# A change to a kernel

A Trainium2 kernel in raw Bass. Each change is traced through the code before it is run; then its result is given, and at the end why.

## The inputs

From the reference program:

~~~python
kernel_name = 'mk_flamingo_gated_d2_seqx_r4_e16a57'
~~~

The reference program's inputs, by name, type and shape:

~~~text
x: float32 [4, 1024, 256]
ctx_1024: float32 [4, 64, 256]
mask_Bx1x1xS2_bf1: bool [4, 1, 1, 64]
g_xattn: float32 [2]
g_ffn: float32 [2]
L0_xattn_Wq: float32 [256, 256]
L0_xattn_Wk: float32 [256, 256]
L0_xattn_Wv: float32 [256, 256]
L0_xattn_Wo: float32 [256, 256]
L0_ffn_input_ids: int32 [2, 128]
L0_ffn_gate_w: float32 [16, 256]
L0_ffn_gate_b: float32 [16]
L0_ffn_w13: float32 [16, 256, 256]
L0_ffn_w2: float32 [16, 256, 128]
L0_ffn_w13_s: float32 [256, 256]
L0_ffn_w2_s: float32 [256, 128]
L1_xattn_Wq: float32 [256, 256]
L1_xattn_Wkv: float32 [256, 512]
L1_xattn_Wout: float32 [256, 256]
L1_xattn_bout: float32 [256]
L1_ffn_weight: float32 [256, 256]
L1_ffn_ln_gamma: float32 [256]
L1_ffn_ln_beta: float32 [256]
~~~

## The kernel

This version passes the check below. Parts that the changes do not touch are left out, as marked.

~~~python
from contextlib import ExitStack
import concourse.bass as bass
from concourse import mybir
import numpy as np
ACT = mybir.ActivationFunctionType
ALU = mybir.AluOpType
AX = mybir.AxisListType
F32, F16, BF16 = mybir.dt.float32, mybir.dt.float16, mybir.dt.bfloat16
U8, U32 = mybir.dt.uint8, mybir.dt.uint32
RADD = bass.bass_isa.ReduceOp.add
RMAX = bass.bass_isa.ReduceOp.max
P = 128
B, L, D = 4, 1024, 256
CTX = 64
H, DH = 16, 16
KH = D // P
NT = B * L // P
CH = 512
TC = CH // P
E = 16
NE = E + 1
# ... lines 22 to 24 left out
WS = 64.0
# ... lines 26 to 30 left out
PARTS = 3
# ... lines 32 to 41 left out
class Ring:
# ... lines 43 to 49 left out
    def bank(self, name):
        return self.first + self.names.index(name) % RING
    def full(self, c, name):
        return c * len(self.names) + self.full_before + self.names.index(name) + 1
# ... lines 54 to 57 left out
    def free(self, c, name):
# ... lines 59 to 67 left out
class Order:
    def __init__(self, eng, sem, base):
        self.eng, self.sem, self.base, self.n = eng, sem, base, 0
    def mark(self, ins):
        self.n += 1
        ins.then_inc(self.sem, 1)
    def wait(self):
        self.eng.wait_ge(self.sem, self.base + self.n)
    def hold(self, tick):
        hold(self.eng, self.sem, self.base + self.n, tick)
def flamingo(nc, x, ctxT, mask, g_xattn, g_ffn, wqT0, wkT0, wvT0, woT0, gwT, gb, w13T, w2T, w13sT, w2sT,
# ... lines 79 to 82 left out
    with ExitStack() as ctx:
        def sb(name, shape, dt):
            return ctx.enter_context(nc.sbuf_tensor(name, shape, dt))
        ps = ctx.enter_context(nc.psum_tensor("ps", [P, 8, 512], F32))
        x_sb = sb("x_sb", [P, NT, D], F32)
        region0 = sb("region0", [P, NT * D], F32)
# ... lines 89 to 92 left out
        def view(region, name, shape, dt):
            size = 1
            for s in shape[1:]:
                size *= s
            words = size * mybir.dt.size(dt) // 4
            off = at.get(region.name, 0)
            at[region.name] = off + words
            assert off + words <= region.shape[1], (name, off + words)
            v = region[0:shape[0], off:off + words]
            if dt != F32:
                v = v.bitcast(dt)
            if len(shape) > 2:
                names = "abcd"[:len(shape) - 1]
                v = v.rearrange(f"p ({' '.join(names)}) -> p {' '.join(names)}",
                                **dict(zip(names[1:], shape[2:])))
            return v
# ... lines 109 to 113 left out
        identb = sb("identb", [P, P], BF16)
# ... lines 115 to 127 left out
        LN_MARKS = 2
        def ln_vector(eng, order, c, eps, s_var, s_rstd, s_xn, free=None):
            for j in range(TC):
                ins = eng.bn_stats(stats[:, j, :], tile_of(c * TC + j))
            order.mark(ins)
            order.hold(s_tick)
            for j in range(TC):
                ins = eng.bn_aggr(mv[:, j, :], stats[:, j, :])
            order.mark(ins)
            order.wait()
            eng.tensor_scalar(ve[:], mv[:, :, 1], eps, None, ALU.add).then_inc(s_var, 1)
            eng.wait_ge(s_rstd, c + 1)
            if free:
                eng.wait_ge(*free)
            for j in range(TC):
                eng.tensor_scalar(xn[:, j, :], tile_of(c * TC + j), mv[:, j, 0:1], rstd[:, j:j + 1],
                                  ALU.subtract, ALU.mult).then_inc(s_xn, 1)
# ... lines 145 to 147 left out
        class Pe:
# ... lines 149 to 151 left out
            def slot(self, name):
                return ps[:, self.ring.bank(name), :]
# ... lines 154 to 159 left out
            def full(self, ins):
                ins.then_inc(self.full_sem, 1)
# ... lines 162 to 170 left out
        def credit(ins, sem, n=1):
            ins.then_inc(sem, n)
# ... lines 173 to 177 left out
        w13h = view(region2, "w13h", [P, NE, KH * D], F16)
        w13l = view(region2, "w13l", [P, NE, KH * D], F16)
        w2h = view(region2, "w2h", [P, NE, D], F16)
        w2l = view(region2, "w2l", [P, NE, D], F16)
# ... lines 182 to 187 left out
        kT_sb = view(small, "kT", [P, KH, B * CTX], F32)
        bd = view(small, "bd", [P, 8], F32)
        mrow = view(small, "mrow", [P, B * CTX // 4], F32).bitcast(U8)
# ... lines 191 to 203 stand in the diff
                for dst, src in ((ctxT_sb, ctxT), (wkT_sb, wkT0), (wvT_sb, wvT0), (wqT_sb, wqT0), (woT_sb, woT0),
# ... lines 205 to 218 stand in the diff
                act.dma_start(tg[:, 0:2], g_xattn.partition_broadcast(P)).then_inc(s_gate, 16)
                act.dma_start(tg[:, 2:4], g_ffn.partition_broadcast(P)).then_inc(s_gate, 16)
# ... lines 221 to 225 left out
                for c in range(2 * B):
                    act.dma_start(x_sb[:, c * TC:(c + 1) * TC, :],
# ... lines 228 to 237 stand in the diff
                nc.gpsimd.memset(ident[:], 0.0).then_inc(s_pself, 1)
                nc.gpsimd.memset(identb[:], 0.0).then_inc(s_pself, 1)
# ... lines 240 to 253 left out
            def _(pe):
                pe.wait_ge(s_in, 7 * 16)
                for m in range(KH):
                    for kh in range(KH):
                        ins = nc.tensor.matmul(ps[:, m, 0:B * CTX], wkT_sb[:, kh, m * P:(m + 1) * P],
                                               ctxT_sb[:, kh, :], start=kh == 0, stop=kh == KH - 1)
                    ins.then_inc(s_kT, 1)
                for b in range(B):
                    for dup in range(2):
                        for kh in range(KH):
                            ins = nc.tensor.matmul(ps[64 * dup:64 * dup + CTX, 2 + b, 0:D],
                                                   ctxT_sb[:, kh, b * CTX:(b + 1) * CTX], wvT_sb[:, kh, :],
                                                   start=kh == 0, stop=kh == KH - 1)
                    ins.then_inc(s_v, 1)
            @block.vector
            def _(dve):
# ... lines 270 to 286 left out
                for m in range(KH):
                    for j in range(8):
                        nc.vector.tensor_scalar(kbd[:, m, :, j * CTX:(j + 1) * CTX],
                                                kT_sb[:, m, :].rearrange("p (b k) -> p b k", b=B),
                                                bd[:, j:j + 1], None, ALU.mult)
                dve.wait_ge(s_v, B)
                for b in range(B):
                    for dup in range(2):
                        r = slice(64 * dup, 64 * dup + CTX)
# ... lines 296 to 308 stand in the diff
        oT = view(small, "oT", [P, KH, CH], F32)
# ... lines 310 to 313 left out
        junk = view(small, "junk", [P, 4], F32)
        with ExitStack() as sc:
            def sem(name):
                return sc.enter_context(nc.semaphore("a_" + name))
# ... lines 318 to 321 left out
            ring = Ring(queries + rest, before=(4, 4, 0))
            ring_last = Ring(rest, before=(4 + (CHUNKS - 1) * 16, 4 + (CHUNKS - 1) * OF_ACT, (CHUNKS - 1) * OF_DVE))
            s_full, s_act, s_dve = sem("bank_full"), sem("act_moved"), sem("dve_moved")
# ... lines 325 to 331 stand in the diff
                        body(b * 2 + h, h, b, b + h, True)
                body(CHUNKS - 2, 0, B - 1, B - 1, False)
            @block.gpsimd
            def _(pool):
                def normalise(c):
                    for j in range(TC):
                        pool.wait_ge(s_rsum, c * TC + j + 1)
                        pr = prob[:, j, :].rearrange("p (h k) -> p h k", k=CTX)
                        nc.gpsimd.tensor_tensor(pr, pr, rsum[:, j, :].unsqueeze(2).to_broadcast([P, H, CTX]),
                                                ALU.mult).then_inc(s_prob, 1)
                def body(c, h, b, b_next, more):
                    if h == 0:
                        pool.wait_ge(s_act, c * OF_ACT + 4 + CREDIT)
                        nc.gpsimd.tensor_copy(vcur[:], vbd[:, bass.ds(b, 1), :].rearrange("p a n -> p (a n)")).then_inc(s_vcur, 1)
                    if more:
                        ln_pool(nc.gpsimd, c + 2, s_var, s_rstd)
                    normalise(c + 1)
                ln_pool(nc.gpsimd, 0, s_var, s_rstd)
                ln_pool(nc.gpsimd, 1, s_var, s_rstd)
                normalise(0)
                chunks(pool, body)
# ... lines 353 to 358 stand in the diff
                def move_queries(rg, c):
# ... lines 360 to 363 left out
                def exp(c, j):
                    act.wait_ge(s_shift, c * TC + j + 1 + 2)
                    nc.scalar.activation(prob[:, j, :], prob[:, j, :], ACT.Exp, scale=SCALE).then_inc(s_exp, 1)
# ... lines 367 to 369 left out
                def move_outputs(rg, c):
                    for k in range(KH):
# ... lines 372 to 377 stand in the diff
                    for j in range(1, TC):
                        exp(c + 1, j)
# ... lines 380 to 392 stand in the diff
                    dve.wait_ge(s_scores, c * TC + j + 1)
                    order.mark(nc.vector.tensor_reduce(nmx[:, j, :], s3, AX.X, ALU.max, negate=True))
# ... lines 395 to 418 left out
                FIRST, EACH = 2 * LN_MARKS + 2 * TC, LN_MARKS + 2 * TC
                def body(c, h, b, b_next, more):
# ... lines 421 to 433 stand in the diff
                sems = (s_full, s_act, s_dve)
                pe_first, pe, pe_last = (Pe(nc.tensor, rg, sems) for rg in (ring_first, ring, ring_last))
                def queries_of(pe, period, c):
                    for kh in range(KH):
                        pe.wait_free(period, f"x{kh}")
                        for j in range(TC):
                            if kh == 0:
                                eng.wait_ge(s_xn, c * TC + j + 1)
# ... lines 442 to 520 left out
        cT = view(region1, "cT", [P, 2 * CH], BF16)
# ... lines 522 to 536 left out
        chosen = view(small, "chosen", [P, E], F32)
        comb = view(small, "comb", [P, E], F32)
        crest = view(small, "crest", [P, E], F32)
        csum = view(small, "csum", [P, 2], F32)
        cparts = view(small, "cparts", [P, PARTS * E], BF16)
        junk = view(small, "junk", [P, 4], F32)
        CB = 2
        xT_ps = ps[:, 3, 0:D].rearrange("p (k n) -> p k n", k=KH)
        lg_ps = ps[:, 3, D:D + E]
        ct_ps = ps[0:PARTS * E, 3, D + 2 * E:D + 2 * E + P // 2].bitcast(BF16)
        with ExitStack() as sc:
            def sem(name):
                return sc.enter_context(nc.semaphore("e_" + name))
            s_in, s_const, s_gw = sem("in"), sem("const"), sem("gate_weights")
            s_var, s_rstd, s_xn, s_xT, s_xh, s_xl = sem("var"), sem("rstd"), sem("xn"), sem("xT"), sem("xh"), sem("xl")
            s_lg, s_nlg, s_exp, s_cp = sem("logits"), sem("neg_logits"), sem("exp"), sem("cparts")
            s_ct, s_cT, s_front = sem("comb_transposed"), sem("cT"), sem("front_self")
            s_gu, s_silu, s_t, s_h, s_self = sem("gate_up"), sem("silu"), sem("t"), sem("h"), sem("self")
            s_y, s_yread = sem("y"), sem("y_read")
            FRONT, CHOOSE = 17, 7
            block = sc.enter_context(nc.Block())
            CHUNKS = 2 * B
            PER = NE // TC
# ... lines 560 to 567 stand in the diff
            @block.sync
            def _(sp):
                sp.dma_start(gw_sb[:], gwT.rearrange("(k p) n -> p k n", p=P)).then_inc(s_in, 16)
                sp.dma_start(gbb[:], gb.partition_broadcast(P)).then_inc(s_in, 16)
                sp.wait_ge(s_in, 32)
            @block.gpsimd
            def _(pool):
# ... lines 575 to 580 left out
                for part in range(PARTS):
                    pool.wait_ge(s_const, 3 + part)
                    nc.gpsimd.affine_select(out=selE[:], in_=selE[:], compare_op=ALU.not_equal, fill=1.0, base=-E * part,
                                            pattern=[[-1, E], [0, P]], channel_multiplier=1).then_inc(s_const, 1)
                with pool.Fori(0, NT) as f:
                    pool.wait_ge(s_var, f + 1)
                    nc.gpsimd.tensor_tensor(rstd[:, 0:1], ve[:, 0:1], half[:, 0:1], ALU.pow).then_inc(s_rstd, 1)
                    pool.wait_ge(s_nlg, f + 1)
                    nc.gpsimd.tensor_tensor(eg[:], euler[:], nlg[:], ALU.pow).then_inc(s_exp, 1)
            @block.scalar
            def _(act):
                act.wait_ge(s_const, 6)
                credit(nc.scalar.activation(junk[:, 1:2], half[:, 0:1], ACT.Copy), s_cT, 1)
                def high(f):
                    act.wait_ge(s_xT, f + 1)
                    nc.scalar.activation(xh[:, :, slot(f)], xT_ps, ACT.Copy).then_inc(s_xh, 1)
                def move_comb(f):
                    act.wait_ge(s_ct, f + 1)
                    nc.scalar.activation(cT[0:PARTS * E, slot(f)], ct_ps, ACT.Copy).then_inc(s_cT, 1)
# ... lines 600 to 608 stand in the diff
                        f, k = (c + 1) * TC + t, PER * t + 1
                        silu(c, k, 1)
                        if route:
                            high(f)
# ... lines 613 to 618 left out
            def _(dve):
                credit(nc.vector.memset(junk[:, 3:4], 0.0), s_yread, 1)
                credit(nc.vector.memset(junk[:, 2:3], 0.0), s_t, 1)
                dve.wait_ge(s_in, 32)
                dve.wait_ge(s_const, 6)
                nc.vector.tensor_scalar(gwh[:], gw_sb[:], WS, None, ALU.mult).then_inc(s_gw, 1)
                dve.wait_ge(s_gw, 1)
                nc.vector.scalar_tensor_tensor(out=gwl[:], in0=gw_sb[:], scalar=WS, in1=gwh[:], op0=ALU.mult,
                                               op1=ALU.subtract).then_inc(s_gw, 1)
                def norm(f):
                    order = Order(dve, s_front, f * FRONT)
                    order.mark(nc.vector.bn_stats(stats[:, 0, :], tile_of(f)))
                    order.hold(s_tick)
                    order.mark(nc.vector.bn_aggr(mv[:, 0, :], stats[:, 0, :]))
                    order.wait()
                    nc.vector.tensor_scalar(ve[:, 0:1], mv[:, 0, 1:2], 1e-5, None, ALU.add).then_inc(s_var, 1)
                    dve.wait_ge(s_rstd, f + 1)
                    nc.vector.tensor_scalar(xn[:, 0, :], tile_of(f), mv[:, 0, 0:1], rstd[:, 0:1],
                                            ALU.subtract, ALU.mult).then_inc(s_xn, 1)
                def low(f):
                    dve.wait_ge(s_xh, f + 1)
                    nc.vector.tensor_tensor(xl[:, :, slot(f)], xT_ps, xh[:, :, slot(f)], ALU.subtract).then_inc(s_xl, 1)
                def negate(f):
                    dve.wait_ge(s_lg, f + 1)
                    nc.vector.tensor_scalar(nlg[:], lg_ps, -1.0 / WS, None, ALU.mult).then_inc(s_nlg, 1)
                def choose(f):
                    order = Order(dve, s_front, f * FRONT + 2)
                    def step(ins):
                        order.mark(ins)
                        order.wait()
                    dve.wait_ge(s_exp, f + 1)
                    step(nc.vector.tensor_scalar(e1[:], eg[:], 1.0, None, ALU.add))
# ... lines 651 to 656 left out
                    step(nc.vector.tensor_copy(idxf[:], idx[:]))
                    step(nc.vector.tensor_tensor(eq[:], iota[:].unsqueeze(1).to_broadcast([P, TOPK, E]),
                                                 idxf[:, 0:TOPK].unsqueeze(2).to_broadcast([P, TOPK, E]), ALU.is_equal))
                    assert order.n == CHOOSE, order.n
                def weigh(f):
                    order = Order(dve, s_front, f * FRONT + 2 + CHOOSE)
                    def step(ins):
                        order.mark(ins)
                        order.wait()
                    step(nc.vector.tensor_reduce(chosen[:], eq[:].rearrange("p r e -> p e r"), AX.X, ALU.add))
                    step(nc.vector.tensor_tensor(comb[:], chosen[:], sg[:], ALU.mult))
                    step(nc.vector.tensor_reduce(csum[:, 0:1], comb[:], AX.X, ALU.add))
                    step(nc.vector.reciprocal(csum[:, 1:2], csum[:, 0:1]))
                    step(nc.vector.tensor_scalar(comb[:], comb[:], csum[:, 1:2], ROUTE_SCALE, ALU.mult, ALU.mult))
                    step(nc.vector.tensor_copy(cparts[:, 0:E], comb[:]))
                    step(nc.vector.tensor_tensor(crest[:], comb[:], cparts[:, 0:E], ALU.subtract))
                    step(nc.vector.tensor_copy(cparts[:, E:2 * E], crest[:]))
                    nc.vector.tensor_tensor(cparts[:, 2 * E:3 * E], crest[:], cparts[:, E:2 * E],
                                            ALU.subtract).then_inc(s_cp, 1)
                    assert order.n + 2 + CHOOSE == FRONT, order.n
                def hidden(c, k, par):
                    order = Order(dve, s_self, (c * NE + k) * 2)
                    dve.wait_ge(s_silu, c * NE + k + 1)
                    t = s_buf[:, par, :]
                    if not (isinstance(k, int) and k == 0):
                        t = t_buf[:, par, :]
                        nc.vector.tensor_tensor(t, ps[:, CB, :], s_buf[:, par, :], ALU.mult).then_inc(s_t, 1)
                        dve.wait_ge(s_t, c * E + k + 1)
                    order.mark(nc.vector.scalar_tensor_tensor(out=h_buf[:, par, :], in0=ps[:, 5 + 2 * par, :],
                                                              scalar=1.0 / WS, in1=t, op0=ALU.mult, op1=ALU.mult))
                    order.wait()
# ... lines 688 to 699 stand in the diff
                        f, k = (c + 1) * TC + t, PER * t + 1
                        for i, beside in enumerate(((norm,), (low, negate), (choose,), (weigh,))):
# ... lines 702 to 705 left out
                    xt = x_sb[:, bass.ds(c * TC, TC), :].rearrange("p t d -> p (t d)")
                    nc.vector.scalar_tensor_tensor(out=xt, in0=ps[:, 0:2, :].rearrange("p a n -> p (a n)"), scalar=tgw[:, 0:1],
                                                   in1=xt, op0=ALU.mult, op1=ALU.add).then_inc(s_yread, 1)
                chunks(dve, tile, chunk)
            @block.tensor
            def _(pe):
# ... lines 712 to 718 stand in the diff
                    ins.then_inc(s_xT, 1)
                def logits(f):
                    pe.wait_ge(s_xl, f + 1)
                    n = 0
                    for kh in range(KH):
                        for xt, wt in ((xh, gwh), (xh, gwl), (xl, gwh)):
                            ins = nc.tensor.matmul(lg_ps, xt[:, kh, slot(f)], wt[:, kh, :], start=n == 0, stop=n == 5)
                            n += 1
                    ins.then_inc(s_lg, 1)
                def comb_transposed(f):
                    hold(pe, s_cp, f + 1, s_tick)
                    nc.tensor.transpose(ct_ps, cparts[:], identb[:]).then_inc(s_ct, 1)
                def gate_up(c, k, par):
                    def w(t, kh, half_):
                        return t[:, bass.ds(k, 1), kh * D + half_ * P:kh * D + half_ * P + P].rearrange("p a n -> p (a n)")
                    cols = bass.ds((c % 2) * CH, CH)
                    for half_ in range(2):
                        o = ps[:, 4 + 2 * par + half_, :]
# ... lines 737 to 741 left out
                    if not (isinstance(k, int) and k == 0):
                        pe.wait_ge(s_t, c * E + k)
# ... lines 744 to 746 left out
                def down(c, k, par, last=False):
                    pe.wait_ge(s_h, c * NE + k + 1)
                    for j in range(TC):
                        o = ps[:, j // 2, (j % 2) * D:(j % 2 + 1) * D]
                        for n, (ht, wt) in enumerate(((hh, w2h), (hh, w2l), (hl, w2h))):
                            ins = nc.tensor.matmul(o, ht[:, par, j * P:(j + 1) * P],
                                                   wt[:, bass.ds(k, 1), :].rearrange("p a n -> p (a n)"),
# ... lines 754 to 763 stand in the diff
                    pe.wait_ge(s_yread, c + 1)
                    for a in range(2):
                        nc.tensor.matmul(ps[:, a, :], onesb[:], zeros[:], start=True, stop=False, skip_group_check=True)
                    with pe.Fori(0, TC) as t:
                        f, k = (c + 1) * TC + t, PER * t + 1
                        for i in range(PER):
                            gate_up(c, k + i, (1 + i) % 2)
                            if i == 1 and route:
# ... lines 772 to 777 stand in the diff
                    down(c, E, 0, last=True).then_inc(s_y, 1)
                chunks(pe, tile, chunk)
        reset(region1, region2, small)
        qp = view(region1, "qp", [P, PARTS, KH, L], BF16)
        kp = view(region1, "kp", [P, PARTS, KH, KEYS], BF16)
# ... lines 783 to 789 left out
        junk = view(small, "junk", [P, 4], F32)
        KCH = ((0, CH), (CH, CH), (2 * CH, CTX))
        VT = ((0, 2), (2, 2), (4, 2), (6, 1), (7, 1), (8, 1))
        with ExitStack() as sc:
            def sem(name):
                return sc.enter_context(nc.semaphore("r_" + name))
            QN = [f"q{m}{h}" for h in range(2) for m in range(KH)]
            KN = [f"k{m}{n}" for n in range(3) for m in range(KH)]
            ring = Ring([(f"x{k}{h}", "act") for h in range(2) for k in range(KH)] + [(n, "dve") for n in QN + KN] +
                        [(f"v{n}", "act") for n in range(len(VT))])
            N_ACT, N_SPLIT = 4 + len(VT), len(QN + KN)
            s_full, s_act, s_dve = sem("bank_full"), sem("act_moved"), sem("dve_moved")
            s_var, s_rstd, s_xn = sem("var"), sem("rstd"), sem("xn")
            s_in, s_ctx, s_const, s_self = sem("in"), sem("ctx"), sem("const"), sem("self")
            s_high, s_parts, s_stored = sem("high"), sem("parts"), sem("stored")
            SELF = 2 * LN_MARKS + N_SPLIT
            STORES = 2 * 2 * PARTS + NG
            block = sc.enter_context(nc.Block())
# ... lines 808 to 828 left out
            def _(pool):
                credit(nc.gpsimd.memset(junk[:, 0:1], 0.0), s_stored, 1)
                nc.gpsimd.memset(vs[:, KT - 1], 0.0).then_inc(s_const, 1)
                pool.wait_ge(s_const, 1)
                nc.gpsimd.memset(vs[:, :, :, DH:32], 1.0).then_inc(s_const, 1)
                with pool.Fori(0, 2 * B) as c:
                    ln_pool(nc.gpsimd, c, s_var, s_rstd)
            @block.scalar
            def _(act):
                credit(nc.scalar.activation(junk[:, 1:2], half[:, 0:1], ACT.Copy), s_act, CREDIT)
                act.wait_ge(s_const, 2)
                with act.Fori(0, B) as b:
# ... lines 841 to 846 left out
                    for name in QN + KN:
                        m, n = int(name[1]), int(name[2])
                        off, size = KCH[n]
                        act.wait_ge(s_full, ring.full(b, name))
                        nc.scalar.activation((qp if name[0] == "q" else kp)[:, 0, m, off:off + size],
                                             ps[:, ring.bank(name), 0:size], ACT.Copy).then_inc(s_high, 1)
                    for n, (t0, nt) in enumerate(VT):
                        rows = P if t0 < KT - 1 else KEYS - (KT - 1) * P
                        act.wait_ge(s_full, ring.full(b, f"v{n}"))
                        nc.scalar.activation(vs[0:rows, t0:t0 + nt, :, 0:DH],
                                             ps[0:rows, ring.bank(f"v{n}"), 0:nt * D].rearrange("p (t h d) -> p t h d", t=nt, d=DH),
                                             ACT.Copy).then_inc(s_act, 1)
# ... lines 859 to 869 stand in the diff
                        parts = (qp if name[0] == "q" else kp)[:, :, m, off:off + size]
                        dve.wait_ge(s_high, b * N_SPLIT + i + 1)
                        nc.vector.tensor_tensor(rest[:, i % 2, 0:size], ps[:, ring.bank(name), 0:size], parts[:, 0],
                                                ALU.subtract).then_inc(s_dve, 1)
                        dve.wait_ge(s_dve, ring.moved(b, name)[1])
                        order.mark(nc.vector.tensor_copy(parts[:, 1], rest[:, i % 2, 0:size]))
# ... lines 876 to 882 stand in the diff
                eng.wait_ge(s_in, 3 * 16)
                with eng.Fori(0, B) as b:
                    for h in range(2):
                        for k in range(KH):
                            name = f"x{k}{h}"
                            pe.wait_free(b, name)
                            for j in range(TC):
                                if k == 0:
                                    eng.wait_ge(s_xn, (b * 2 + h) * TC + j + 1)
# ... lines 892 to 931 left out
        mparts = view(small, "mparts", [P, L // P, PARTS * G], BF16)
        rc = view(small, "rc", [P, 2, TC * G], F32)
        junk = view(small, "junk", [P, 4], F32)
# ... lines 935 to 941 stand in the diff
            if n * G <= CH:
# ... lines 943 to 989 left out
        with ExitStack() as sc:
            def sem(name):
                return sc.enter_context(nc.semaphore("c_" + name))
            s_load = [sem(f"load{i}") for i in range(NBUF)]
            s_const, s_self = sem("const"), sem("self")
            s_sfull, s_sread = sem("s_full"), sem("s_read")
# ... lines 996 to 998 left out
            SELF = 6
            block = sc.enter_context(nc.Block())
# ... lines 1001 to 1008 left out
            def _(sp):
                def load(v, buf):
                    for slot in range(6):
                        r = slice(slot * DH, (slot + 1) * DH)
                        for dst, dram, part in ((qa, q_parts, Q_SLOTS[slot]), (ka, k_parts, K_SLOTS[slot])):
                            src = dram.rearrange("b k a c r n -> (b k a) c r n")[bass.ds(v, 1), part]
                            sp.dma_start(dst[r, buf], src.rearrange("x (h d) n -> d (x h) n", d=DH)).then_inc(s_load[buf], 16)
                    sp.dma_start(vg[:, buf], v_parts[bass.ds(v, 1)].rearrange("x p n -> p (x n)")).then_inc(s_load[buf], 16)
# ... lines 1017 to 1059 left out
            def _(act):
# ... lines 1061 to 1065 left out
                def body(u, r, i):
                    for n, (k, h0) in enumerate(t_list):
# ... lines 1068 to 1075 left out
                        if nq > CH // 2:
                            src, dst = ps[0:rows, b0:b0 + 2, 0:nq], pT[0:rows, k % 2, h0:h0 + 2, 0:nq]
                        else:
                            src = ps[0:rows, b0:b0 + 2, :].rearrange("p a (h n) -> p (a h) n", h=2)[:, :, 0:nq]
                            dst = pT[0:rows, k % 2, :, 0:nq]
# ... lines 1081 to 1084 left out
            def _(dve):
                credit(nc.vector.memset(junk[:, 2:3], 0.0), s_sread, FREE)
                nc.vector.memset(ka[STACK:MR], 1.0).then_inc(s_const, 1)
                def consume(base, marks, items, u, first=N_FIRST):
                    order = Order(dve, s_self, marks)
                    n = 0
                    for kind, i in items:
                        if kind not in RINGED:
                            continue
                        bank = ps[:, S_BANKS[(n + first) % FREE], :]
# ... lines 1095 to 1131 left out
            def _(pe):
                def run(items, base, u, buf, third, nxt, first=N_FIRST):
                    n = 0
                    for kind, i in items:
                        if kind in RINGED:
                            bank = ps[:, S_BANKS[(n + first) % FREE], :]
# ... lines 1138 to 1211 left out
        junk = view(small, "junk", [P, 4], F32)
        with ExitStack() as sc:
            def sem(name):
                return sc.enter_context(nc.semaphore("o_" + name))
# ... lines 1216 to 1219 left out
            ring = Ring(products(0) + products(1), before=(4, 2, 2))
            ring_last = Ring(products(0) + [("y0", "act"), ("y1", "act")], previous=["dve", "dve", "act", "act"],
                             before=(4 + (B - 1) * 12, 2 + (B - 1) * 8, 2 + (B - 1) * 4))
            s_full, s_act, s_dve = sem("bank_full"), sem("act_moved"), sem("dve_moved")
            s_var, s_rstd, s_xn = sem("var"), sem("rstd"), sem("xn")
            s_self, s_onc = sem("self"), sem("onc")
            block = sc.enter_context(nc.Block())
# ... lines 1227 to 1232 left out
            def _(pool):
                with pool.Fori(0, CHUNKS) as c:
                    ln_pool(nc.gpsimd, c, s_var, s_rstd)
            @block.scalar
            def _(act):
# ... lines 1238 to 1245 left out
                def move_x(rg, period, names, c):
                    for k, name in enumerate(names):
                        act.wait_ge(s_full, rg.full(period, name))
                        nc.scalar.activation(xgT[:, k, bass.ds(c * CH, CH)], ps[:, rg.bank(name), :], ACT.Identity,
                                             scale=gambet[:, 0, k:k + 1], bias=gambet[:, 1, k:k + 1]).then_inc(s_act, 1)
# ... lines 1251 to 1261 left out
            def _(dve):
# ... lines 1263 to 1276 left out
                def body(rg, period, h, c, more):
                    add(rg, period, h, c + 1)
                    ln_vector(nc.vector, Order(dve, s_self, (c + 1) * LN_MARKS), c + 1, 1e-3, s_var, s_rstd, s_xn,
                              free=(s_full, rg.full(period, f"x1{h}")))
# ... lines 1281 to 1304 left out
                def transposes(rg, period, names, c):
                    pe = sides[rg]
                    for k, name in enumerate(names):
                        pe.wait_free(period, name)
                        for j in range(TC):
                            if k == 0:
                                eng.wait_ge(s_xn, c * TC + j + 1)
                            ins = nc.tensor.transpose(pe.slot(name)[:, j * P:(j + 1) * P], xn[:, j, k * P:(k + 1) * P], ident[:])
                        pe.full(ins)
# ... lines 1314 to 1322 left out
        with ExitStack() as sc:
            def sem(name):
                return sc.enter_context(nc.semaphore("f_" + name))
# ... lines 1326 to 1329 left out
            def _(pool):
                pool.wait_ge(s_part, 1)
                nc.gpsimd.partition_all_reduce(sc1[:, 2:3], sc1[:, 0:1], P, RMAX).then_inc(s_all, 1)
                nc.gpsimd.partition_all_reduce(sc1[:, 3:4], sc1[:, 1:2], P, RADD).then_inc(s_all, 1)
# ... lines 1334 to 1376 left out
            def _(pe):
                pe.wait_ge(s_part, 2)
                with pe.Fori(0, B) as b:
                    for h in range(2):
                        c = b * 2 + h
                        pe.wait_ge(s_xq, c + 1)
                        for j in range(TC):
                            for kh in range(KH):
                                ins = nc.tensor.matmul(ps[:, 2 * h + j // 2, (j % 2) * D:(j % 2 + 1) * D],
                                                       xq[:, h, kh, j * P:(j + 1) * P], wf_sb[:, kh, :],
                                                       start=kh == 0, stop=kh == KH - 1)
                        ins.then_inc(s_y, 1)
            @block.sync
            def _(sp):
                with sp.Fori(0, 2 * B) as c:
                    sp.wait_ge(s_added, c + 1)
                    sp.dma_start(out[bass.ds(c * CH, CH), :].rearrange("(t p) d -> p t d", p=P),
                                 x_sb[:, bass.ds(c * TC, TC), :]).then_inc(s_out, 16)
                sp.wait_ge(s_out, 2 * B * 16)
# ... lines 1396 to 1402 left out
    ins = {
        "x": a["x"].reshape(B * L, D),
        "ctxT": t(a["ctx_1024"].reshape(B * CTX, D)),
        "mask": a["mask_Bx1x1xS2_bf1"].reshape(B, CTX).view(np.uint8),
        "g_xattn": a["g_xattn"], "g_ffn": a["g_ffn"],
        "wqT0": t(a["L0_xattn_Wq"]), "wkT0": t(a["L0_xattn_Wk"]), "wvT0": t(a["L0_xattn_Wv"]), "woT0": t(a["L0_xattn_Wo"]),
# ... lines 1409 to 1424 left out
~~~

## The check

Each version is built for the chip and then run in the instruction-level simulator with its race detector on. The run must end, and the outputs must be finite and agree with the reference within bounds. A version can fail by a data race, a semaphore race, a deadlock, NaN or inf, wrong values, a read of memory that it has not written, or a refusal by the build. The simulator fills memory that was never written with NaN and refuses most reads of bytes that still belong to an earlier tile.

## Change 1, to the kernel above

~~~diff
--- before.py
+++ after.py
@@ -191,13 +191,14 @@
         mneg = view(small, "mneg", [P, B * CTX], F32)
         maskb = sb("maskb", [P, B, 512], BF16)
         onesb = sb("onesb", [P, P], BF16)
-        stage = view(region0, "stage", [P, 2, 3 * D], F32)
+        STAGES = 4
+        stage = view(region0, "stage", [P, STAGES + 1, 3 * D], F32)
         with ExitStack() as sc:
             def sem(name):
                 return sc.enter_context(nc.semaphore("p_" + name))
             s_in, s_x, s_gate, s_out = sem("in"), sem("x"), sem("gate"), sem("out")
             s_const, s_self, s_pself = sem("const"), sem("self"), sem("pself")
-            s_kT, s_v, s_stage, s_staged, s_hi = sem("kT"), sem("v"), [sem("stage0"), sem("stage1")], sem("staged"), sem("hi")
+            s_kT, s_v = sem("kT"), sem("v")
             block = sc.enter_context(nc.Block())
             @block.sync
             def _(sp):
@@ -205,14 +206,6 @@
                                  (wf_sb[:], wf)):
                     sp.dma_start(dst, src.rearrange("(k p) n -> p k n", p=P)).then_inc(s_in, 16)
                 sp.dma_start(mrow[0:1, :], mask.rearrange("b s -> (b s)").unsqueeze(0)).then_inc(s_in, 16)
-                for k in range(NE):
-                    if k >= 2:
-                        sp.wait_ge(s_staged, k - 1)
-                    w13 = w13sT if k == 0 else w13T[:, k - 1, :]
-                    w2 = w2sT if k == 0 else w2T[:, k - 1, :]
-                    sp.dma_start(stage[:, k % 2, 0:2 * D].rearrange("p (k n) -> p k n", k=KH),
-                                 w13.rearrange("(k p) n -> p k n", p=P)).then_inc(s_stage[k % 2], 16)
-                    sp.dma_start(stage[:, k % 2, 2 * D:3 * D], w2).then_inc(s_stage[k % 2], 16)
                 sp.wait_ge(s_in, 7 * 16)
             @block.scalar
             def _(act):
@@ -228,10 +221,6 @@
                                   x[c * CH:(c + 1) * CH, :].rearrange("(t p) d -> p t d", p=P)).then_inc(s_x, 16)
                 act.wait_ge(s_gate, 5 * 16)
                 nc.scalar.activation(tg[:], tg[:], ACT.Tanh).then_inc(s_gate, 1)
-                for k in range(NE):
-                    act.wait_ge(s_stage[k % 2], 32 * (k // 2 + 1))
-                    nc.scalar.activation(w13h[:, k, :], stage[:, k % 2, 0:2 * D], ACT.Copy, scale=WS)
-                    nc.scalar.activation(w2h[:, k, :], stage[:, k % 2, 2 * D:3 * D], ACT.Copy, scale=WS).then_inc(s_hi, 1)
                 act.wait_ge(s_x, 2 * B * 16)
             @block.gpsimd
             def _(pool):
@@ -296,13 +285,6 @@
                         nc.vector.tensor_copy(
                             vbd[r, b, :].rearrange("p (a c) -> p a c", c=32)[:, :, dup * DH:(dup + 1) * DH],
                             ps[r, 2 + b, 0:D].rearrange("p (a c) -> p a c", c=32)[:, :, dup * DH:(dup + 1) * DH])
-                for k in range(NE):
-                    dve.wait_ge(s_hi, k + 1)
-                    nc.vector.scalar_tensor_tensor(out=w13l[:, k, :], in0=stage[:, k % 2, 0:2 * D], scalar=WS,
-                                                   in1=w13h[:, k, :], op0=ALU.mult, op1=ALU.subtract)
-                    nc.vector.scalar_tensor_tensor(out=w2l[:, k, :], in0=stage[:, k % 2, 2 * D:3 * D], scalar=WS,
-                                                   in1=w2h[:, k, :], op0=ALU.mult,
-                                                   op1=ALU.subtract).then_inc(s_staged, 1)
         at["small"] = small_base
         xnT = view(small, "xnT", [P, KH, CH], F32)
         qT = view(small, "qT", [P, KH, CH], F32)
@@ -325,7 +307,26 @@
             s_var, s_rstd, s_xn = sem("var"), sem("rstd"), sem("xn")
             s_scores, s_shift, s_exp, s_rsum, s_prob = (sem("scores"), sem("shifted"), sem("exp"), sem("rsum"), sem("prob"))
             s_self, s_vcur = sem("self"), sem("vcur")
+            s_stage, s_high, s_staged = [sem(f"stage{i}") for i in range(STAGES + 1)], sem("high"), sem("staged")
             block = sc.enter_context(nc.Block())
+            def experts_beside(h, b):
+                return [(b * STAGES + 2 * h + i + 1, 2 * h + i, b + 1) for i in range(2)]
+            SHARED = (0, STAGES, 1)
+            def packed(t, k):
+                return t[:, bass.ds(k, 1), :].rearrange("p a n -> p (a n)")
+            @block.sync
+            def _(sp):
+                def load(at_, w13, w2):
+                    sp.dma_start(stage[:, at_, 0:2 * D].rearrange("p (k n) -> p k n", k=KH),
+                                 w13.rearrange("(k p) n -> p k n", p=P)).then_inc(s_stage[at_], 16)
+                    sp.dma_start(stage[:, at_, 2 * D:3 * D], w2).then_inc(s_stage[at_], 16)
+                load(STAGES, w13sT, w2sT)
+                with sp.Fori(0, E // STAGES) as b:
+                    for at_ in range(STAGES):
+                        e = b * STAGES + at_
+                        sp.wait_ge(s_staged, e + 1)
+                        load(at_, w13T[:, bass.ds(e, 1), :].rearrange("p a n -> p (a n)"),
+                             w2T[:, bass.ds(e, 1), :].rearrange("p a n -> p (a n)"))
             def chunks(eng, body):
                 with eng.Fori(0, B - 1) as b:
                     for h in range(2):
@@ -353,6 +354,10 @@
             @block.scalar
             def _(act):
                 credit(nc.scalar.activation(junk[:, 1:2], half[:, 0:1], ACT.Copy), s_act, CREDIT)
+                def high(k, at_, n):
+                    act.wait_ge(s_stage[at_], n * 32)
+                    nc.scalar.activation(packed(w13h, k), stage[:, at_, 0:2 * D], ACT.Copy, scale=WS)
+                    nc.scalar.activation(packed(w2h, k), stage[:, at_, 2 * D:3 * D], ACT.Copy, scale=WS).then_inc(s_high, 1)
                 def move(rg, c, name, dst):
                     act.wait_ge(s_full, rg.full(c, name))
                     nc.scalar.activation(dst, ps[:, rg.bank(name), :], ACT.Copy).then_inc(s_act, 1)
@@ -372,6 +377,8 @@
                         move(rg, c, f"oT{k}", oT[:, k, :])
                 def body(c, h, b, b_next, more):
                     move_queries(ring, c)
+                    for expert in experts_beside(h, b):
+                        high(*expert)
                     move_probs(ring, c)
                     exp(c + 1, 0)
                     move_outputs(ring, c)
@@ -380,13 +387,26 @@
                 move_queries(ring_first, 0)
                 for j in range(TC):
                     exp(0, j)
+                high(*SHARED)
                 chunks(act, body)
+                for expert in experts_beside(1, B - 1):
+                    high(*expert)
                 move_probs(ring_last, 0)
                 move_outputs(ring_last, 0)
             @block.vector
             def _(dve):
                 credit(nc.vector.memset(junk[:, 2:3], 0.0), s_dve, CREDIT)
                 credit(nc.vector.memset(junk[:, 3:4], 0.0), s_shift, 2)
+                credit(nc.vector.memset(junk[:, 0:1], 0.0), s_staged, STAGES)
+                def low(k, signal=True):
+                    at_ = k[1]
+                    dve.wait_ge(s_high, k[0] + 1)
+                    nc.vector.scalar_tensor_tensor(out=packed(w13l, k[0]), in0=stage[:, at_, 0:2 * D], scalar=WS,
+                                                   in1=packed(w13h, k[0]), op0=ALU.mult, op1=ALU.subtract)
+                    ins = nc.vector.scalar_tensor_tensor(out=packed(w2l, k[0]), in0=stage[:, at_, 2 * D:3 * D], scalar=WS,
+                                                         in1=packed(w2h, k[0]), op0=ALU.mult, op1=ALU.subtract)
+                    if signal:
+                        ins.then_inc(s_staged, 1)
                 def shift(c, j, order):
                     bank = 2 * (j % 2)
                     s3 = ps[:, bank:bank + 2, :].rearrange("p a (h k) -> p (a h) k", k=CTX)
@@ -421,13 +441,18 @@
                     order = Order(dve, s_self, c * EACH + FIRST)
                     if more:
                         ln_vector(nc.vector, order, c + 2, 1e-5, s_var, s_rstd, s_xn, free=(s_full, ring.full(c, "x1")))
+                    for expert in experts_beside(h, b):
+                        low(expert)
                     softmax(c + 1, order, lambda: add(ring, c, c))
                 order = Order(dve, s_self, 0)
                 ln_vector(nc.vector, order, 0, 1e-5, s_var, s_rstd, s_xn)
                 ln_vector(nc.vector, order, 1, 1e-5, s_var, s_rstd, s_xn, free=(s_full, ring_first.full(0, "x1")))
                 softmax(0, order, lambda: None)
                 assert order.n == FIRST
+                low(SHARED, signal=False)
                 chunks(dve, body)
+                for expert in experts_beside(1, B - 1):
+                    low(expert)
                 add(ring_last, 0, CHUNKS - 1)
             @block.tensor
             def _(eng):
@@ -560,8 +585,10 @@
             def slot(f):
                 return bass.ds((f % (2 * TC)) * P, P)
             def chunks(eng, tile, chunk):
-                with eng.Fori(0, TC) as t:
-                    tile(t)
+                tile(0, True, False)
+                with eng.Fori(1, TC) as t:
+                    tile(t, True, True)
+                tile(TC, False, True)
                 with eng.Fori(0, CHUNKS - 1) as c:
                     chunk(c, True)
                 chunk(CHUNKS - 1, False)
@@ -600,9 +627,11 @@
                 def silu(c, k, par):
                     act.wait_ge(s_gu, c * NE + k + 1)
                     nc.scalar.activation(s_buf[:, par, :], ps[:, 4 + 2 * par, :], ACT.Silu, scale=1.0 / WS).then_inc(s_silu, 1)
-                def tile(f):
-                    high(f)
-                    move_comb(f)
+                def tile(f, begins, finishes):
+                    if begins:
+                        high(f)
+                    if finishes:
+                        move_comb(f - 1)
                 def chunk(c, route):
                     silu(c, 0, 0)
                     with act.Fori(0, TC) as t:
@@ -688,12 +717,15 @@
                     order.mark(nc.vector.tensor_copy(hh[:, par, :], h_buf[:, par, :]))
                     order.wait()
                     nc.vector.tensor_tensor(hl[:, par, :], h_buf[:, par, :], hh[:, par, :], ALU.subtract).then_inc(s_h, 1)
-                def tile(f):
-                    norm(f)
-                    low(f)
-                    negate(f)
-                    choose(f)
-                    weigh(f)
+                def tile(f, begins, finishes):
+                    if begins:
+                        norm(f)
+                    if finishes:
+                        choose(f - 1)
+                        weigh(f - 1)
+                    if begins:
+                        low(f)
+                        negate(f)
                 def chunk(c, route):
                     hidden(c, 0, 0)
                     with dve.Fori(0, TC) as t:
@@ -712,7 +744,6 @@
                 pe.wait_ge(s_gw, 2)
                 pe.wait_ge(s_const, 6)
                 def transposes(f):
-                    pe.wait_ge(s_cT, f + 1)
                     pe.wait_ge(s_xn, f + 1)
                     for kh in range(KH):
                         ins = nc.tensor.transpose(xT_ps[:, kh, :], xn[:, 0, kh * P:(kh + 1) * P], ident[:])
@@ -754,10 +785,13 @@
                                                    start=False, stop=last and n == 2 and j % 2 == 1,
                                                    skip_group_check=True)
                     return ins
-                def tile(f):
-                    transposes(f)
-                    logits(f)
-                    comb_transposed(f)
+                def tile(f, begins, finishes):
+                    if begins:
+                        transposes(f)
+                    if finishes:
+                        comb_transposed(f - 1)
+                    if begins:
+                        logits(f)
                 def chunk(c, route):
                     pe.wait_ge(s_cT, (c + 1) * TC + 1)
                     gate_up(c, 0, 0)
@@ -772,6 +806,7 @@
                                 logits(f)
                             down(c, k + i - 1, i % 2)
                             if i == 0 and route:
+                                pe.wait_ge(s_cT, f + 1)
                                 transposes(f)
                             if i == PER - 1 and route:
                                 comb_transposed(f)
@@ -859,11 +894,11 @@
             @block.vector
             def _(dve):
                 credit(nc.vector.memset(junk[:, 2:3], 0.0), s_dve, CREDIT)
-                with dve.Fori(0, B) as b:
-                    order = Order(dve, s_self, b * SELF)
-                    for h in range(2):
-                        ln_vector(nc.vector, order, b * 2 + h, 1e-5, s_var, s_rstd, s_xn,
-                                  free=(s_full, ring.full(b, "x10")) if h else None)
+                def batch(b, more):
+                    order = Order(dve, s_self, b * SELF + LN_MARKS)
+                    ln_vector(nc.vector, order, b * 2 + 1, 1e-5, s_var, s_rstd, s_xn, free=(s_full, ring.full(b, "x10")))
+                    if more:
+                        ln_vector(nc.vector, order, b * 2 + 2, 1e-5, s_var, s_rstd, s_xn, free=(s_full, ring.full(b, "x11")))
                     for i, name in enumerate(QN + KN):
                         m, n = int(name[1]), int(name[2])
                         off, size = KCH[n]
@@ -876,7 +911,11 @@
                         order.wait()
                         nc.vector.tensor_tensor(parts[:, 2], rest[:, i % 2, 0:size], parts[:, 1],
                                                 ALU.subtract).then_inc(s_parts, 1)
-                    assert order.n == SELF
+                    assert not more or order.n == SELF
+                ln_vector(nc.vector, Order(dve, s_self, 0), 0, 1e-5, s_var, s_rstd, s_xn)
+                with dve.Fori(0, B - 1) as b:
+                    batch(b, True)
+                batch(B - 1, False)
             @block.tensor
             def _(eng):
                 pe = Pe(nc.tensor, ring, (s_full, s_act, s_dve))
@@ -935,7 +974,7 @@
         S_BANKS, O_BANK = (0, 1, 6), 7
         FREE = len(S_BANKS)
         MR = STACK + PARTS
-        S_SHARE, MT_SHARE = 0.84, 0.88
+        S_SHARE, MT_SHARE = 0.86, 0.94
         s_list = []
         for qt in range(L // P):
             n = CTX + qt * P
~~~

### Trace

1. The diff, hunk by hunk.
- Set-up block: `stage` in region0 grows from 2 to 5 slots of 768 words. The expert loads, the high copies and the low subtractions leave the `p_` block, with `s_stage`, `s_staged` and `s_hi`.
- Attention block: new `s_stage[0..4]`, `s_high`, `s_staged`, a sync queue with a `Fori`, `high` on ScalarE, `low` on VectorE, and a credit of 4 on `s_staged` through `junk[:, 0:1]`.
- Expert block: `chunks` peels the tile loop. `tile(f, begins, finishes)` on ScalarE, VectorE and TensorE skews routing by one tile. `transposes` loses `pe.wait_ge(s_cT, f + 1)`, which moves into `chunk`. PSUM bank 3, `s_front`.
- `r_` block: VectorE body becomes `batch(b, more)`, with layer norm one half ahead. `s_self`.
- Shares 0.86 and 0.94.

2. Stage space. 5 × 768 = 3840 words; region0 has NT * D = 8192 words. Other views in region0 are in lines left out, so the total cannot be formed.

3. Do the loads and reads of one slot stay ordered? The credit sets `s_staged` to 4. The sync queue waits `e + 1`: e = 0..3 pass on the credit, and e = 4 waits for 5, which is the first signalling `low`, expert k = 1 in slot 0. Slot 0 is reloaded only after that. The last trip, e = 15, waits for 16 = 4 + 12 lows, the twelfth being k = 12 in slot 3. `SHARED` uses slot 4 and does not signal, which agrees with the count.

4. Does `high` wait for the right load? For slot i and trip b it waits `n * 32` with n = b + 1: 32 at b = 0, 128 at b = 3. Two DMAs give 16 each per load, and the next load of that slot cannot start until `low` has signalled. The Trainium skill's DMA page warns that two in-flight DMAs on one semaphore give a meaningless partial count; here only the full count of both is awaited, so it closes.

5. Is every expert covered? The bodies run c = 0..5 with (h, b), then c = 6 with (0, 3), and the tail has (1, 3): k = 1..16, and k = 0 by `SHARED`. `low` waits `s_high >= k + 1`, and ScalarE produces in k order. At c = 0 ScalarE needs loads 0 and 1 only, free by credit. At c = 2 it needs loads 4 and 5, which need the lows of VectorE body 0. Those come before VectorE's `softmax(1, …)`, so no circle appears. `junk[:, 0:1]` has no other writer in the printed lines of this block.

6. Operands. `low` is a VectorE operation with SBUF inputs, fp32 and fp16, over all 128 partitions from partition 0, as in the removed code. `high` is a ScalarE copy with scale. Both are legal.

7. Expert block, VectorE order. `tile(0, True, False)` runs `norm(0)`, `low(0)`, `negate(0)`. `tile(1, True, True)` runs `norm(1)`, `choose(0)`, `weigh(0)`, `low(1)`, `negate(1)`. Before, all five of one f ran before the next f.

8. Can `s_front` follow that order? The counts are absolute. `norm` builds `Order(dve, s_front, f * FRONT)` with `FRONT = 17`. It marks `bn_stats` and `bn_aggr`, then calls `order.wait()`, which is `self.eng.wait_ge(self.sem, self.base + self.n)`. `choose` has base `f * FRONT + 2` and 7 marks, by its assert. `weigh` has base `f * FRONT + 9` and 8 marks, by `assert order.n + 2 + CHOOSE == FRONT`. So 17 marks per tile are presumed to be in place before the next tile's `norm`.

9. By hand. `norm(0)`: base 0, marks bring `s_front` to 2, `order.wait()` asks for 2 and passes. `low(0)` and `negate(0)` mark `s_xl` and `s_nlg` only. `norm(1)`: base 17. `bn_stats` brings `s_front` to 3. `order.hold(s_tick)` is given the value 17 + 1 = 18; the body of `hold` is left out. Whatever it does, `bn_aggr` can bring the count to at most 4, and `order.wait()` then asks for 17 + 2 = 19.

10. Could another increment supply the missing 15? They are the marks of `choose(0)` and `weigh(0)`, which stand after `norm(1)` on the same VectorE queue. The Trainium skill's tensor engine page states that VectorE's queue is strict FIFO, so they cannot pass the wait. `s_front` is touched in the printed lines only through these `Order` objects; there is no credit on it, and `norm`, `choose` and `weigh` are outside the diff. The count stays at 4 or below.

11. What the other engines do. GpSimd waits `s_var >= 2` in its trip 1, TensorE waits `s_xn >= 2` in `transposes(1)`, and ScalarE waits `s_xh`'s source `s_xT >= 2`. All depend on `norm(1)`. No engine moves further.

12. The removed `s_cT` wait. `comb_transposed(1)` would wait `s_cp >= 2`, reached through `weigh(1)`, `negate(1)`, `logits(1)`, `low(1)` and `high(1)`; ScalarE issues `high(1)` before `move_comb(0)`. So nothing would order ScalarE's read of `ct_ps` before the overwrite. Also `low(1)` reads bank 3 while `comb_transposed(0)` writes it, and the PSUM page of the Trainium skill calls that a collision. Both lie beyond `norm(1)`, since `comb_transposed(0)` needs `weigh(0)`, which never issues.

13. The `r_` block. The first layer norm takes marks 1..2. `batch(b)` starts at `b * SELF + LN_MARKS`, adds 2 + 2 + N_SPLIT = SELF marks, and the next base matches. The last batch is shorter, as its assert allows. The counts agree there. The share constants feed list building in lines left out, so nothing follows from them.

14. Weighing. The data race and bank conflicts of step 12 are real in the code but unreachable, because the stall comes first. The stall is certain on every schedule, being a wait of VectorE on its own later instructions in the first trip of the peeled loop. The forecast is a hang in the expert block at `norm(1)`.

Verdict before the run: it deadlocks (chance of passing: 3 in 100).

### Result

The version deadlocked.

~~~text
DeadlockException: Deadlock detected!
simulate(): machine quiescent with 11 timeline(s) still parked — deadlock:
  Core 0: DVE waits for an instruction of its own.
  The program has branches, so an instruction said to be still to come may never run.
  Core 0: DVE is stuck at I-2042 (EventSemaphore, just before kernel.py:661): e_front_self (Sem145) is 3 and must be >= 18. DVE I-2030 (BNStats, kernel.py:659) adds 1 on each pass of its loop, and DVE is stuck in that loop at I-2042; 48 more instructions would add to it.
  Core 0: PE is stuck at I-2541 (Matmult, kernel.py:749): e_xn (Sem135) is 1 and must be >= 2. DVE I-2051 (TensorScalarPtr, kernel.py:665) would add 1, but comes 5 instructions after I-2042, where DVE is stuck; 1 more instruction would add to it.
  Core 0: ACT is stuck at I-8472 (FusedRegOps, just before kernel.py:623): e_xT (Sem136) is 1 and must be >= 2. PE I-2542 (Matmult, kernel.py:749) would add 1, but comes 1 instruction after I-2541, where PE is stuck; 1 more instruction would add to it.
  Core 0: PL is stuck at I-1851 (TensorTensor, kernel.py:614): e_var (Sem133) is 1 and must be >= 2. DVE I-
~~~

## Trying a fix

Step 9 found it: `e_front_self` is 3, and DVE's `order.hold` needs 18; the message is cut in PL's line. Separate counts for `norm` and `choose`/`weigh` fit both orders. Step 12's hidden overwrite and collisions need an `s_cT` wait and bank `CB` for early `ct_ps`.

~~~diff
--- before.py
+++ after.py
@@ -570,4 +570,5 @@
         lg_ps = ps[:, 3, D:D + E]
         ct_ps = ps[0:PARTS * E, 3, D + 2 * E:D + 2 * E + P // 2].bitcast(BF16)
+        ct_early = ps[0:PARTS * E, CB, 0:P // 2].bitcast(BF16)
         with ExitStack() as sc:
             def sem(name):
@@ -579,5 +580,6 @@
             s_gu, s_silu, s_t, s_h, s_self = sem("gate_up"), sem("silu"), sem("t"), sem("h"), sem("self")
             s_y, s_yread = sem("y"), sem("y_read")
-            FRONT, CHOOSE = 17, 7
+            s_norm = sem("norm_self")
+            FRONT, CHOOSE = 15, 7
             block = sc.enter_context(nc.Block())
             CHUNKS = 2 * B
@@ -622,7 +624,7 @@
                     act.wait_ge(s_xT, f + 1)
                     nc.scalar.activation(xh[:, :, slot(f)], xT_ps, ACT.Copy).then_inc(s_xh, 1)
-                def move_comb(f):
+                def move_comb(f, src=ct_ps):
                     act.wait_ge(s_ct, f + 1)
-                    nc.scalar.activation(cT[0:PARTS * E, slot(f)], ct_ps, ACT.Copy).then_inc(s_cT, 1)
+                    nc.scalar.activation(cT[0:PARTS * E, slot(f)], src, ACT.Copy).then_inc(s_cT, 1)
                 def silu(c, k, par):
                     act.wait_ge(s_gu, c * NE + k + 1)
@@ -632,5 +634,5 @@
                         high(f)
                     if finishes:
-                        move_comb(f - 1)
+                        move_comb(f - 1, ct_early)
                 def chunk(c, route):
                     silu(c, 0, 0)
@@ -656,5 +658,5 @@
                                                op1=ALU.subtract).then_inc(s_gw, 1)
                 def norm(f):
-                    order = Order(dve, s_front, f * FRONT)
+                    order = Order(dve, s_norm, f * LN_MARKS)
                     order.mark(nc.vector.bn_stats(stats[:, 0, :], tile_of(f)))
                     order.hold(s_tick)
@@ -672,5 +674,5 @@
                     nc.vector.tensor_scalar(nlg[:], lg_ps, -1.0 / WS, None, ALU.mult).then_inc(s_nlg, 1)
                 def choose(f):
-                    order = Order(dve, s_front, f * FRONT + 2)
+                    order = Order(dve, s_front, f * FRONT)
                     def step(ins):
                         order.mark(ins)
@@ -689,5 +691,5 @@
                     assert order.n == CHOOSE, order.n
                 def weigh(f):
-                    order = Order(dve, s_front, f * FRONT + 2 + CHOOSE)
+                    order = Order(dve, s_front, f * FRONT + CHOOSE)
                     def step(ins):
                         order.mark(ins)
@@ -703,5 +705,5 @@
                     nc.vector.tensor_tensor(cparts[:, 2 * E:3 * E], crest[:], cparts[:, E:2 * E],
                                             ALU.subtract).then_inc(s_cp, 1)
-                    assert order.n + 2 + CHOOSE == FRONT, order.n
+                    assert order.n + CHOOSE == FRONT, order.n
                 def hidden(c, k, par):
                     order = Order(dve, s_self, (c * NE + k) * 2)
@@ -757,7 +759,7 @@
                             n += 1
                     ins.then_inc(s_lg, 1)
-                def comb_transposed(f):
+                def comb_transposed(f, dst=ct_ps):
                     hold(pe, s_cp, f + 1, s_tick)
-                    nc.tensor.transpose(ct_ps, cparts[:], identb[:]).then_inc(s_ct, 1)
+                    nc.tensor.transpose(dst, cparts[:], identb[:]).then_inc(s_ct, 1)
                 def gate_up(c, k, par):
                     def w(t, kh, half_):
@@ -790,5 +792,6 @@
                         transposes(f)
                     if finishes:
-                        comb_transposed(f - 1)
+                        pe.wait_ge(s_cT, f)
+                        comb_transposed(f - 1, ct_early)
                     if begins:
                         logits(f)
~~~

`norm(1)` now waits for counts 3 and 4 of its own semaphore; `choose` and `weigh` count 15 per tile. The `s_cT` wait orders each early copy before the next transpose, and `chunk` awaits all four copies before bank `CB` is reused. One more semaphore is the small new cost. The later `r_` block and the share constants have not been reached and could still hide a fault, so the odds stay short of certain. Chance of passing: 80 in 100.

The patched version passed the check.

The pass confirms the split counts: the run gets through the peeled loop and ends. The patch cures the stall and keeps the skew. The overwrite and the collisions of step 12 were never reached before, so the `s_cT` wait and the early bank are not proven alone; no chip ran it. "need … bank `CB`" is too strong: another bank free before `chunk`, such as bank 0, would also serve. No overlap the change sought is given up.

## Why change 1 failed

The deciding rule is from the code, with the strict FIFO of VectorE's queue from step 10: a queue cannot pass a wait that only its own later instructions can meet. The absolute bases were written for the old order, in which `choose(f)` and `weigh(f)` came before `norm(f + 1)`; that order protected the same `norm` lines. A chip would hang at it too (not run).

The trace in hindsight. The forecast was right. Steps 9 and 10 decided it, and both hold. Step 9 left the body of `hold` open, since it is not printed, and named 18 and then 19; the message settles that the stall comes at 18, so `bn_aggr` and the wait for 19 are never reached. Step 11's stalls of PE, ACT and Pool agree with the message. The two faults of step 12, the overwrite of `ct_ps` and the bank collision, were not reached in the failing run; the patched version answers both: `pe.wait_ge(s_cT, f)` precedes `comb_transposed(f - 1, ct_early)`, and `ct_early` lies in bank `CB`, which is 2, instead of bank 3. Step 2 could not total region0, since other views are left out.

To carry over. When a change reorders or skews stages that share one self-semaphore with absolute bases such as `f * FRONT`, recount the marks issued before each wait in the new order, at the first trip where stages of two tiles meet.
